# A change to a kernel

A Trainium2 kernel in Tile. Each change is traced through the code before it is run; then its result is given, and at the end why.

## The inputs

From the reference program:

~~~python
kernel_name = 'mk_flamingo_gated_d2_seqx_r4_b9a48d'
~~~

The reference program's inputs, by name, type and shape:

~~~text
x: float32 [16, 112, 256]
ctx_1024: float32 [16, 375, 256]
g_xattn: float32 [2]
g_ffn: float32 [2]
L0_xattn_Wq: float32 [16, 256, 16]
L0_xattn_bq: float32 [16, 16]
L0_xattn_Wk: float32 [16, 256, 16]
L0_xattn_bk: float32 [16, 16]
L0_xattn_Wv: float32 [16, 256, 16]
L0_xattn_bv: float32 [16, 16]
L0_xattn_Wo: float32 [256, 256]
L0_xattn_bo: float32 [256]
L0_ffn_router_w: float32 [256, 14]
L0_ffn_rms_w: float32 [14, 256]
L0_ffn_w1: float32 [14, 256, 512]
L0_ffn_w2: float32 [14, 512, 256]
L0_ffn_rms_w_s: float32 [2, 256]
L0_ffn_w1_s: float32 [2, 256, 512]
L0_ffn_w2_s: float32 [2, 512, 256]
L1_xattn_Wq: float32 [256, 256]
L1_xattn_bq: float32 [256]
L1_xattn_Wk: float32 [256, 256]
L1_xattn_bk: float32 [256]
L1_xattn_Wv: float32 [256, 256]
L1_xattn_bv: float32 [256]
L1_xattn_Wo: float32 [256, 256]
L1_xattn_bo: float32 [256]
L1_ffn_router_w: float32 [4, 256]
L1_ffn_rn_g: float32 [256]
L1_ffn_rn_b: float32 [256]
L1_ffn_w1: float32 [4, 256, 512]
L1_ffn_ln_g: float32 [4, 512]
L1_ffn_ln_b: float32 [4, 512]
L1_ffn_w2: float32 [4, 512, 256]
L1_ffn_on_g: float32 [256]
L1_ffn_on_b: float32 [256]
~~~

## The kernel

This version passes the check below. Parts that the changes do not touch are left out, as marked.

~~~python
from contextlib import ExitStack
import concourse.bass as bass
import concourse.tile as tile
from concourse import mybir
# ... lines 5 to 10 stand in the diff
PSUM = bass.MemoryType.PSUM
P = 128
B, TQ, S, D = 16, 112, 375, 256
KD = D // P
N = B * TQ
NT = N // P
SC = 125
NSC = S // SC
NH, HD = 16, 16
HP = 32
NQ = 4
ER, ES = 14, 2
# ... lines 23 to 28 stand in the diff
_n = 0
# ... lines 30 to 36 stand in the diff
    _n += _w
NCOLS = _n
NROWS = 4 * D + 4
@with_exitstack
# ... lines 41 to 47 stand in the diff
    keep = ctx.enter_context(tc.tile_pool(name="keep", bufs=1))
    wpool = ctx.enter_context(tc.tile_pool(name="wpool", bufs=3))
    work = ctx.enter_context(tc.tile_pool(name="work", bufs=3))
    def bc(ap, shape):
        return ap.unsqueeze(len(ap.shape)).to_broadcast(shape)
    def load(src, shape, name):
        t = const.tile(shape, F32, tag=name, name=name)
# ... lines 55 to 63 stand in the diff
        nc.scalar.dma_start(out=x_sb[:, i : i + 2, :], in_=x_t[:, i : i + 2, :])
    wv0_sb = load(wv0, [P, KD, D], "wv0")
# ... lines 66 to 73 stand in the diff
    wk1_sb = load(wk1, [P, KD, D], "wk1")
    wv1_sb = load(wv1, [P, KD, D], "wv1")
    wo1_sb = load(wo1, [P, KD, D], "wo1")
    def col(name, j=0, n=1):
        c = COLS[name] + j
        return cols_sb[:, c : c + n]
    ident = const.tile([P, P], F32, tag="ident", name="ident")
    make_identity(nc, ident)
    eps = const.tile([P, 2], F32, tag="eps", name="eps")
    nc.vector.memset(eps[:, 0:1], EPS)
    nc.vector.memset(eps[:, 1:2], RMS_EPS)
# ... lines 85 to 90 stand in the diff
    for j, g in enumerate((0, 1, 3, 3)):
        nc.vector.tensor_scalar(
            rowsg[:, j, :], rows_sb[:, j * D : (j + 1) * D], tg[:, g : g + 1], None, ALU.mult
        )
    def stats_of(mv, i, src):
        st = work.tile([P, 6], F32, tag="bnst", name="bnst")
        nc.vector.bn_stats(st, src)
        nc.vector.bn_aggr(mv[:, i, :], st)
    def small(name, w=NT):
        return work.tile([P, w], F32, tag=name, name=name, bufs=2)
    def rstd_of(mv):
        std, rstd = small("std"), small("rstd")
        nc.scalar.activation(std, mv[:, :, 1], AF.Sqrt, bias=eps[:, 0:1])
        nc.vector.reciprocal(rstd, std)
        return rstd
    def again(mv, rstd, which):
        ms, rt, inv = small("ms"), small("rt"), small("inv")
        nc.vector.tensor_mul(ms, rstd, rstd)
        nc.vector.tensor_mul(ms, ms, mv[:, :, 1])
# ... lines 110 to 121 stand in the diff
                )
                for k in range(KD):
                    nc.tensor.transpose(pt[:, k, j, :], xn[:, k * P : (k + 1) * P], ident)
            nc.scalar.copy(
# ... lines 126 to 137 stand in the diff
        nc.vector.tensor_reduce(sm, g, AX.X, ALU.add)
        nc.vector.reciprocal(sm, sm)
# ... lines 140 to 146 stand in the diff
            nc.vector.tensor_reduce(top, left, AX.X, ALU.max)
# ... lines 148 to 168 stand in the diff
        for i in range(NT):
            nc.gpsimd.tensor_add(x_sb[:, i, :], x_sb[:, i, :], rowsg[:, j, :])
    def out_proj(pool, tag, i, oT, wo_sb, g, mv):
        po = pool.tile([P, D], F32, tag=tag, name="po")
        for k in range(KD):
            nc.tensor.matmul(
                po, oT[:, k, i * P : (i + 1) * P], wo_sb[:, k, :],
                start=(k == 0), stop=(k == KD - 1),
            )
        nc.vector.scalar_tensor_tensor(
            x_sb[:, i, :], po, tg[:, g : g + 1], x_sb[:, i, :], ALU.mult, ALU.add
        )
        stats_of(mv, i, x_sb[:, i, :])
    blocks = [(t, min(4, NT - t)) for t in range(0, NT, 4)]
    mv0 = mv_tile("mv0")
    for i in range(NT):
        stats_of(mv0, i, x_sb[:, i, :])
    rstd0 = rstd_of(mv0)
    mv1 = mv_tile("mv1")
    with tc.tile_pool(name="a0", bufs=2) as a0, tc.tile_pool(
        name="a0_s", bufs=2, space=PSUM
    ) as ps_s, tc.tile_pool(name="a0_t", bufs=2, space=PSUM) as ps_t, tc.tile_pool(
        name="a0_mm", bufs=1, space=PSUM
    ) as ps_mm, tc.tile_pool(name="a0_o", bufs=1, space=PSUM) as ps_o:
        oT = keep.tile([P, KD, N], F32, tag="oT", name="oT0")
        xT = keep.tile([P, KD, N], F32, tag="xT", name="xT")
        vas = []
        for j in range(2):
            t = a0.tile([SC, NSC, NH, HP], F32, tag=f"va{j}", name=f"va{j}", bufs=1)
            nc.gpsimd.memset(t, 0.0)
            nc.gpsimd.memset(t[:, :, :, HD : HD + 1], 1.0)
            vas.append(t)
        bqs = a0.tile([P, NQ], F32, tag="bqs", name="bqs", bufs=1)
        nc.vector.tensor_scalar(bqs, col("bq0", 0, NQ), HD**-0.5, None, ALU.mult)
        G = 4
        kts, qts = {}, {}
        def bank(early):
            if early:
                return ps_s.tile([P, 2, 512], F32, tag="s", name="pearly")[:, 0, :]
            return ps_mm.tile([P, 512], F32, tag="mm", name="pmm")
        def keys(b, c, early=False):
            if c == 0:
                kts[b] = a0.tile([P, KD, S], F32, tag="kt", name="kt")
# ... lines 212 to 218 stand in the diff
        def values(b, s0, n, early=False):
            pv = bank(early)[:SC].rearrange("p (j d) -> p j d", d=D)
            for j in range(n):
# ... lines 222 to 228 stand in the diff
                nc.vector.tensor_copy(
                    vas[b % 2][:, s0 + j, :, 0:HD],
                    pv[:, j, :].rearrange("p (h k) -> p h k", k=HD),
                )
        def queries(b0, c, early=False):
            if c == 0:
                qts[b0 // G] = a0.tile([P, NQ, G * TQ], F32, tag="qt", name="qt")
            pq = bank(early)[:, : G * TQ]
            for k in range(KD):
                nc.tensor.matmul(
                    pq, wq0_sb[:, k, c * P : (c + 1) * P],
                    xT[:, k, b0 * TQ : (b0 + G) * TQ],
                    start=(k == 0), stop=(k == KD - 1),
                )
            nc.scalar.activation(
                qts[b0 // G][:, c, :], pq, AF.Identity, bias=bqs[:, c : c + 1], scale=HD**-0.5
            )
        def turned(i, early=False):
            pt = bank(early).rearrange("p (k j t) -> p k j t", k=KD, j=2)
            for j in range(2):
                xn = work.tile([P, D], F32, tag="xn", name="xn")
                nc.vector.tensor_scalar(
                    xn, x_sb[:, i + j, :], mv0[:, i + j, 0:1], rstd0[:, i + j : i + j + 1],
                    ALU.subtract, ALU.mult,
                )
                for k in range(KD):
                    nc.tensor.transpose(pt[:, k, j, :], xn[:, k * P : (k + 1) * P], ident)
                nc.gpsimd.tensor_add(x_sb[:, i + j, :], x_sb[:, i + j, :], rowsg[:, 0, :])
            nc.scalar.copy(
                xT[:, :, i * P : (i + 2) * P], pt.rearrange("p k j t -> p k (j t)")
            )
        def scores(b, c, j0):
            sp = ps_s.tile([P, 2, 512], F32, tag="s", name="sp")
            qt, kt = qts[b // G], kts[b]
            t0 = (b % G) * TQ
            for j in range(2):
                r = (j0 + j) * HP
                nc.tensor.matmul(
                    sp[:TQ, j, :S], qt[r : r + HP, c, t0 : t0 + TQ], kt[r : r + HP, c // 2, :],
# ... lines 268 to 270 left out
            nc.vector.tensor_reduce(mx, sp[:TQ, :, :S], AX.X, ALU.max, negate=True)
            p = a0.tile([TQ, 2, S], F32, tag="p", name="p", bufs=3)
            for j in range(2):
                nc.scalar.activation(p[:, j, :], sp[:TQ, j, :S], AF.Exp, bias=mx[:, j : j + 1])
            return p
        def turn(p):
            pT = a0.tile([SC, 2, NSC * TQ], F32, tag="pT", name="pT", bufs=3)
            for j in range(2):
                pp = ps_t.tile([SC, NSC * TQ], F32, tag="t", name="pp")
                for s in range(NSC):
                    nc.tensor.transpose(
                        pp[:, s * TQ : (s + 1) * TQ], p[:, j, s * SC : (s + 1) * SC],
                        ident[:TQ, :TQ],
# ... lines 284 to 300 left out
        def first_turn(b):
            pt = bank(False)[:TQ].rearrange("p (c m) -> p c m", m=P)
            for c in range(NQ):
                nc.tensor.transpose(pt[:, c, :], outs[b][:, c, :], ident)
            ph = pt.rearrange("p c (j k) -> p (c j) k", k=HP)
            rs = a0.tile([TQ, NH], F32, tag="rs", name="rs")
            nc.vector.reciprocal(rs, ph[:, :, HD])
            o = a0.tile([TQ, NH, HD], F32, tag="o", name="o")
            nc.vector.tensor_tensor(o, ph[:, :, 0:HD], bc(rs, [TQ, NH, HD]), ALU.mult)
            outs[b] = o.rearrange("p h k -> p (h k)")
        def second_turn(b):
            pt = bank(False)[:, : KD * TQ].rearrange("p (k t) -> p k t", k=KD)
            of = outs.pop(b)
            for k in range(KD):
                nc.tensor.transpose(pt[:, k, :], of[:, k * P : (k + 1) * P], ident[:TQ, :TQ])
            for k in range(KD):
                nc.scalar.activation(
                    oT[:, k, b * TQ : (b + 1) * TQ], pt[:, k, :], AF.Identity,
                    bias=col("bv0", k),
                )
        for c in range(KD):
            keys(0, c, True)
        values(0, 0, 2, True)
        values(0, 2, 1, True)
        for i in (0, 2):
            turned(i, True)
        for c in range(NQ):
            queries(0, c, True)
        pairs = [(b, c, j0) for b in range(B) for c in range(NQ) for j0 in (0, 2)]
        NP = NQ * 2
        side = {}
        def at(step, f, *args):
            side.setdefault(step, []).append((f, args))
        def project(i):
            out_proj(ps_mm, "mm", i, oT, wo0_sb, 0, mv1)
# ... lines 336 to 341 stand in the diff
                at(n0 + 4, values, b + 1, 0, 2)
                at(n0 + 5, values, b + 1, 2, 1)
            if b % G == G - 1 and b + 1 < B:
                for c in range(NQ):
                    at(n0 + 4 + c, queries, b + 1, c)
            if b in (0, 1, 3, 5, 6):
                at(n0 + 7 if b != 3 else n0 + 6, turned, {0: 4, 1: 6, 3: 8, 5: 10, 6: 12}[b])
            at(n0 + NP + 3, first_turn, b)
            at(n0 + NP + 5, second_turn, b)
            last_of[b] = n0 + NP + 5
        for i in range(NT):
            b = ((i + 1) * P - 1) // TQ
            at(last_of[b] + 2, project, i)
        turning, applying = None, None
        po = None
        for n in range(len(pairs) + max(side) - len(pairs) + 1):
            if n < len(pairs):
                p = scores(*pairs[n])
            turned_now = (turning[0], turn(turning[1])) if turning is not None else None
            for f, args in side.get(n, ()):
                f(*args)
            if applying is not None:
                b, c, j0 = applying[0]
                if c == 0 and j0 == 0:
                    po = ps_o.tile([P, NQ, TQ], F32, tag="av", name="po")
                apply(b, c, j0, applying[1], po)
                if c == NQ - 1 and j0 == 2:
                    outs[b] = a0.tile([P, NQ, TQ], F32, tag="oS", name="oS")
                    nc.vector.tensor_copy(outs[b], po)
            applying = turned_now
            turning = (pairs[n], p) if n < len(pairs) else None
    rstd1 = rstd_of(mv1)
    rt, inv = again(mv1, rstd1, 1)
    sc1 = small("sc1")
# ... lines 376 to 384 stand in the diff
                nc.tensor.matmul(
                    pr[:, i, :], xT[:, k, i * P : (i + 1) * P], router0_sb[:, k, :],
                    start=(k == 0), stop=(k == KD - 1),
# ... lines 388 to 408 stand in the diff
                for k in range(KD):
                    nc.tensor.matmul(
                        ph[:, : n * P], a[:, k, m * P : (m + 1) * P],
                        xT[:, k, t0 * P : (t0 + n) * P],
                        start=(k == 0), stop=(k == KD - 1),
# ... lines 414 to 420 stand in the diff
                for m in range(KH):
                    nc.tensor.matmul(
# ... lines 423 to 441 stand in the diff
        name="a1_mm", bufs=3, space=PSUM
    ) as ps_mm, tc.tile_pool(name="a1_s", bufs=2, space=PSUM) as ps_s, tc.tile_pool(
        name="a1_o", bufs=1, space=PSUM
    ) as ps_o:
        oT = keep.tile([P, KD, N], F32, tag="oT", name="oT1")
        def keys_values1(b):
            kt = a1.tile([P, KD, S], F32, tag="kt1", name="kt1")
            for c in range(KD):
# ... lines 450 to 456 stand in the diff
            v = a1.tile([SC, NSC, D], F32, tag="v1", name="v1", bufs=3)
            for s in range(NSC):
# ... lines 459 to 465 stand in the diff
            return kt, v
        G = 4
        def queries1(b0):
            qt = a1.tile([P, KD, G * TQ], F32, tag="qt1", name="qt1")
            for c in range(KD):
                pq = ps_mm.tile([P, G * TQ], F32, tag="mm", name="pq1")
                for k in range(KD):
                    nc.tensor.matmul(
                        pq, wq1_sb[:, k, c * P : (c + 1) * P],
                        xT[:, k, b0 * TQ : (b0 + G) * TQ],
                        start=(k == 0), stop=(k == KD - 1),
                    )
                nc.scalar.activation(qt[:, c, :], pq, AF.Identity, bias=col("bq1", c))
            return qt
        def scores1(b, qt, kt):
            ps = ps_s.tile([TQ, S], F32, tag="s", name="ps1")
            t0 = (b % G) * TQ
            for c in range(KD):
                nc.tensor.matmul(
                    ps, qt[:, c, t0 : t0 + TQ], kt[:, c, :],
                    start=(c == 0), stop=(c == KD - 1),
                )
            mx = a1.tile([TQ, 1], F32, tag="mx1", name="mx1")
            nc.vector.tensor_reduce(mx, ps, AX.X, ALU.max, negate=True)
            nc.vector.tensor_scalar(mx, mx, D**-0.5, None, ALU.mult)
            p = a1.tile([TQ, S], F32, tag="p1", name="p1")
            sm = a1.tile([TQ, 1], F32, tag="sm1", name="sm1")
            nc.scalar.activation(p, ps, AF.Exp, bias=mx, scale=D**-0.5, accum_out=sm)
            rs = a1.tile([TQ, 1], F32, tag="rs1", name="rs1")
            nc.vector.reciprocal(rs, sm)
            return p, rs
        def attend1(b, v, p, rs):
            ppT = ps_o.tile([SC, NSC, TQ], F32, tag="pT", name="ppT")
            for s in range(NSC):
                nc.tensor.transpose(ppT[:, s, :], p[:, s * SC : (s + 1) * SC], ident[:TQ, :TQ])
            pT = a1.tile([SC, NSC, TQ], F32, tag="pT1", name="pT1")
            nc.vector.tensor_copy(pT, ppT)
            pa = ps_o.tile([TQ, D], F32, tag="av", name="pa1")
            for s in range(NSC):
                nc.tensor.matmul(
                    pa, pT[:, s, :], v[:, s, :], start=(s == 0), stop=(s == NSC - 1)
                )
            att = a1.tile([TQ, D], F32, tag="att", name="att")
            nc.vector.tensor_scalar(att, pa, rs, None, ALU.mult)
            pt = ps_o.tile([P, KD, TQ], F32, tag="ot", name="pot1")
            for k in range(KD):
                nc.tensor.transpose(pt[:, k, :], att[:, k * P : (k + 1) * P], ident[:TQ, :TQ])
            for k in range(KD):
                cut = slice(b * TQ, (b + 1) * TQ)
# ... lines 515 to 520 stand in the diff
        done = 0
        prev = None
        for b in range(B + 1):
            if b < B:
                kt, v = pending
# ... lines 526 to 531 stand in the diff
                attend1(*prev)
            prev = cur
            while done < NT and (done + 1) * P <= b * TQ:
                out_proj(ps_mm, "mm", done, oT, wo1_sb, 1, mv3)
                done += 1
    rstd3 = rstd_of(mv3)
    _, inv3 = again(mv3, rstd3, 0)
    with tc.tile_pool(name="f1", bufs=2) as f1, tc.tile_pool(
        name="f1_h", bufs=3, space=PSUM
    ) as ps_h, tc.tile_pool(name="f1_t", bufs=3, space=PSUM) as ps_t, tc.tile_pool(
        name="f1_y", bufs=2, space=PSUM
    ) as ps_y:
        xT = transposed(ps_t, "t", mv3, rstd3)
        rg = f1.tile([P, KD, E1], F32, tag="rg", name="rg", bufs=1)
        rb = f1.tile([P, KD, P], F32, tag="rb", name="rb", bufs=1)
        for k in range(KD):
            nc.vector.tensor_scalar(rg[:, k, :], router1_sb[:, k, :], col("rn_g", k), None, ALU.mult)
            nc.vector.tensor_copy(rb[:, k, :], col("rn_b", k).to_broadcast([P, P]))
        pb = ps_h.tile([P, E1], F32, tag="h", name="pb")
        for k in range(KD):
            nc.tensor.matmul(
                pb, rb[:, k, :], router1_sb[:, k, :], start=(k == 0), stop=(k == KD - 1)
            )
        rbias = f1.tile([P, E1], F32, tag="rbias", name="rbias", bufs=1)
        nc.vector.tensor_copy(rbias, pb)
        pr = ps_y.tile([P, NT, E1], F32, tag="y", name="pr1")
        for i in range(NT):
            for k in range(KD):
                nc.tensor.matmul(
                    pr[:, i, :], xT[:, k, i * P : (i + 1) * P], rg[:, k, :],
                    start=(k == 0), stop=(k == KD - 1),
                )
        sh = [P, NT, E1]
# ... lines 565 to 571 stand in the diff
            for e in range(E1):
                a = wpool.tile([P, KD, HID], F32, tag="w1", name="w1b_sb")
                nc.sync.dma_start(out=a, in_=w1b[e].rearrange("(k p) h -> p k h", p=P))
                c = wpool.tile([P, KH, D], F32, tag="w2", name="w2b_sb")
                nc.sync.dma_start(out=c, in_=w2b[e].rearrange("(k p) d -> p k d", p=P))
                for t0, n in blocks:
                    yield e, a, c, t0, n
        def normed(e, a, c, t0, n):
            zs = []
            for j in range(n):
                i = t0 + j
                ph = ps_h.tile([P, HID], F32, tag="h", name="ph1")
                for k in range(KD):
                    nc.tensor.matmul(
                        ph, xT[:, k, i * P : (i + 1) * P], a[:, k, :],
                        start=(k == 0), stop=(k == KD - 1),
                    )
                mvh = f1.tile([P, 1, 2], F32, tag="mvh", name="mvh", bufs=4)
                stats_of(mvh, 0, ph)
                r = f1.tile([P, 1], F32, tag="rh", name="rh", bufs=4)
                nc.scalar.activation(r, mvh[:, 0, 1:2], AF.Sqrt, bias=eps[:, 0:1])
                nc.vector.reciprocal(r, r)
                z = f1.tile([P, HID], F32, tag="z", name="z", bufs=8)
                nc.vector.tensor_scalar(z, ph, mvh[:, 0, 0:1], r, ALU.subtract, ALU.mult)
                zs.append(z)
            return zs
        def output1(e, a, c, t0, n, zs):
            hT = f1.tile([P, KH, 4 * P], F32, tag="hT1", name="hT1")
            for m in range(KH):
                pt = ps_t.tile([P, 4 * P], F32, tag="t", name="ptz")
                for j in range(n):
                    nc.tensor.transpose(
                        pt[:, j * P : (j + 1) * P], zs[j][:, m * P : (m + 1) * P], ident
                    )
                nc.scalar.activation(
                    hT[:, m, : n * P], pt[:, : n * P], AF.Relu,
                    bias=col("ln_b", e * KH + m), scale=col("ln_g", e * KH + m),
                )
            for j in range(n):
                i = t0 + j
                py = ps_y.tile([P, D], F32, tag="y", name="py1")
                for m in range(KH):
                    nc.tensor.matmul(
                        py, hT[:, m, j * P : (j + 1) * P], c[:, m, :],
                        start=(m == 0), stop=(m == KH - 1),
                    )
                gate = gates1[:, i, e : e + 1]
                if e == 0:
                    nc.vector.tensor_scalar(acc[:, i, :], py, gate, None, ALU.mult)
                else:
                    nc.vector.scalar_tensor_tensor(
                        acc[:, i, :], py, gate, acc[:, i, :], ALU.mult, ALU.add
                    )
                if e == E1 - 1:
                    finish(i)
        def finish(i):
            stats_of(mv4, i, acc[:, i, :])
            r = f1.tile([P, 1], F32, tag="rh", name="rf", bufs=4)
            nc.scalar.activation(r, mv4[:, i, 1:2], AF.Sqrt, bias=eps[:, 0:1])
            nc.vector.reciprocal(r, r)
            y = f1.tile([P, D], F32, tag="yf", name="yf", bufs=3)
            nc.vector.tensor_scalar(y, acc[:, i, :], mv4[:, i, 0:1], r, ALU.subtract, ALU.mult)
            nc.gpsimd.tensor_mul(y, y, rowsg[:, 2, :])
            nc.gpsimd.tensor_add(y, y, x_sb[:, i, :])
            nc.sync.dma_start(out=out[i * P : (i + 1) * P, :], in_=y)
        prev = None
        first = True
        for unit in experts1():
            zs = normed(*unit)
            if first:
                add_bias_rows(3)
                first = False
            if prev is not None:
                output1(*prev)
            prev = (*unit, zs)
# ... lines 647 to 653 stand in the diff
    import concourse.bacc as bacc
    from concourse.bass_utils import run_bass_kernel_spmd
    a = {k: np.asarray(v) for k, v in inputs.items()}
    def split(w):
        return w.reshape(KD, P, -1).transpose(1, 0, 2)
    def heads(w):
        return w.transpose(1, 0, 2).reshape(D, NH * HD)
    def slots(w):
        z = np.zeros(w.shape[:-2] + (2, 2, 4, 2, HD), w.dtype)
        v = w.reshape(w.shape[:-2] + (2, 4, 2, HD))
        for u in range(2):
            z[..., u, :, u, :] = v[..., u, :]
        return z.reshape(w.shape[:-2] + (NQ * P,))
# ... lines 667 to 672 stand in the diff
    cols = np.concatenate(
        [
            columns(slots(a["L0_xattn_bq"]), NQ),
            columns(a["L0_xattn_bk"], KD),
            columns(by_slot(a["L0_xattn_bv"].reshape(D)), KD),
# ... lines 678 to 684 stand in the diff
            columns(a["L1_ffn_ln_g"], E1 * KH),
            columns(a["L1_ffn_ln_b"], E1 * KH),
        ],
        axis=1,
    )
    rows = np.concatenate(
        [
            a["L0_xattn_bo"], a["L1_xattn_bo"], a["L1_ffn_on_g"], a["L1_ffn_on_b"],
            a["g_xattn"], a["g_ffn"],
        ]
    )[None]
    laid = {
        "x": a["x"].reshape(N, D),
        "ctxT": a["ctx_1024"].reshape(B, S, KD, P).transpose(3, 0, 2, 1),
        "wq0": split(slots(q0)),
        "wk0": split(heads(a["L0_xattn_Wk"])),
        "wv0": split(heads(a["L0_xattn_Wv"])),
        "wo0": split(by_slot(a["L0_xattn_Wo"])),
        "wq1": split(a["L1_xattn_Wq"].T),
        "wk1": split(a["L1_xattn_Wk"].T),
        "wv1": split(a["L1_xattn_Wv"].T),
        "wo1": split(a["L1_xattn_Wo"].T),
        "cols": cols,
# ... lines 708 to 715 stand in the diff
        "w2b": a["L1_ffn_w2"],
    }
    nc = bacc.Bacc("TRN2", target_bir_lowering=False, num_devices=1)
    arrays, args = {}, []
    for name in _ARGS:
        v = np.ascontiguousarray(laid[name])
        arrays[f"in_{name}_dram"] = v
        args.append(
            nc.dram_tensor(
                f"in_{name}_dram", v.shape, mybir.dt.from_np(v.dtype), kind="ExternalInput"
            ).ap()
        )
    args.append(nc.dram_tensor("out_0_dram", (N, D), F32, kind="ExternalOutput").ap())
    with tile.TileContext(nc) as tc:
        tile_flamingo(tc, *args)
    r = run_bass_kernel_spmd(nc, [arrays], core_ids=[0])
    return r.results[0]["out_0_dram"].reshape(B, TQ, D)
~~~

## The check

Each version is built for the chip and then run in the instruction-level simulator with its race detector on. The run must end, and the outputs must be finite and agree with the reference within bounds. A version can fail by a data race, a semaphore race, a deadlock, NaN or inf, wrong values, a read of memory that it has not written, or a refusal by the build. The simulator fills memory that was never written with NaN and refuses most reads of bytes that still belong to an earlier tile. Tile gives a tile its slot at its first write; tiles of one tag take their slots in the order in which the code first writes them, while other ready work may be reordered; a deadlock over slots is found when the kernel is built. The race detector takes semaphore waits and drains, with what follows from them, as order. Queue order serves between TensorE's matmuls and transposes, except in the row-tile case below; on another engine it does not order a compute instruction's write after an earlier compute instruction's read, whatever the distance. It also counts as data races, when nothing orders them, two engines on one PSUM bank and 32-partition quadrant, reads included; two matmuls from different row tiles of one tiling mode into one bank and quadrant; and two Pool instructions in which different Q7 cores both read or both write the same 16 partitions, the cores being counted from each operand's start partition. A wait on an engine's compute instruction covers its earlier compute instructions. Most reads of SBUF or PSUM bytes last written under another tensor's name are refused, padding included.

## Change 1, to the kernel above

~~~diff
--- before.py
+++ after.py
@@ -5,6 +5,7 @@
 from concourse.masks import make_identity
 from concourse._compat import with_exitstack
 F32 = mybir.dt.float32
+I32 = mybir.dt.int32
 AF = mybir.ActivationFunctionType
 ALU = mybir.AluOpType
 AX = mybir.AxisListType
@@ -23,6 +24,8 @@
 HID = 512
 KH = HID // P
 E1 = 4
+TILES0 = 2 * NT + ER - 1
+WR = KD * HID + KH * D + KD
 EPS = 1e-5
 RMS_EPS = 1.1920929e-07
 COLS = {}
@@ -30,7 +33,7 @@
 for _name, _w in (
     ("bq0", NQ), ("bk0", KD), ("bv0", KD),
     ("bq1", KD), ("bk1", KD), ("bv1", KD),
-    ("rms", (ER + ES) * KD), ("rn_g", KD), ("rn_b", KD),
+    ("rms", ES * KD), ("rn_g", KD), ("rn_b", KD),
     ("ln_g", E1 * KH), ("ln_b", E1 * KH),
 ):
     COLS[_name] = _n
@@ -41,7 +44,7 @@
 def tile_flamingo(
     ctx: ExitStack, tc: tile.TileContext,
     x, ctxT, wq0, wk0, wv0, wo0, wq1, wk1, wv1, wo1, cols, rows,
-    router0, router1, w1, w2, w1s, w2s, w1b, w2b, out,
+    router0, router1, wr, w1s, w2s, w1b, w2b, out,
 ):
     nc = tc.nc
     const = ctx.enter_context(tc.tile_pool(name="const", bufs=1))
@@ -55,9 +58,13 @@
         nc.sync.dma_start(out=t, in_=src)
         return t
     x_sb = keep.tile([P, NT, D], F32, tag="x", name="x_sb")
-    ctx_sb = keep.tile([P, B, KD, S], F32, tag="ctx", name="ctx_sb")
     x_t = x.rearrange("(i p) d -> p i d", p=P)
-    nc.sync.dma_start(out=ctx_sb[:, 0], in_=ctxT[:, 0])
+    ctx_pool = ctx.enter_context(tc.tile_pool(name="ctxp", bufs=4))
+    ctxs = {}
+    def context(b):
+        ctxs[b] = ctx_pool.tile([P, KD, S], F32, tag="ctx", name="ctx_sb")
+        nc.sync.dma_start(out=ctxs[b], in_=ctxT[:, b])
+    context(0)
     wk0_sb = load(wk0, [P, KD, D], "wk0")
     cols_sb = load(cols, [P, NCOLS], "cols")
     for i in range(0, NT, 2):
@@ -66,8 +73,7 @@
     wq0_sb = load(wq0, [P, KD, NQ * P], "wq0")
     rows_sb = load(rows.to_broadcast([P, NROWS]), [P, NROWS], "rows")
     wo0_sb = load(wo0, [P, KD, D], "wo0")
-    for b in range(1, B):
-        nc.sync.dma_start(out=ctx_sb[:, b], in_=ctxT[:, b])
+    context(1)
     router0_sb = load(router0, [P, KD, ER], "router0")
     router1_sb = load(router1, [P, KD, E1], "router1")
     wq1_sb = load(wq1, [P, KD, D], "wq1")
@@ -85,6 +91,27 @@
     revi = const.tile([P, ER], F32, tag="revi", name="revi")
     for e in range(ER):
         nc.gpsimd.memset(revi[:, e : e + 1], float(ER - e))
+    ones = const.tile([P, P], F32, tag="ones", name="ones")
+    nc.gpsimd.memset(ones, 1.0)
+    below = const.tile([P, P], F32, tag="below", name="below")
+    nc.gpsimd.affine_select(
+        out=below, in_=ones, pattern=[[1, P]], compare_op=ALU.is_gt, fill=0.0, base=0,
+        channel_multiplier=-1,
+    )
+    marks_i = const.tile([P, 48], I32, tag="marks_i", name="marks_i")
+    nc.gpsimd.iota(marks_i, pattern=[[1, 48]], base=0, channel_multiplier=0)
+    marks = const.tile([P, 48], F32, tag="marks", name="marks")
+    nc.vector.tensor_copy(marks, marks_i)
+    full_marks = const.tile([P, NT], F32, tag="fmarks", name="full_marks")
+    nc.vector.tensor_scalar(full_marks, marks[:, :NT], float(P), None, ALU.mult)
+    dram = ctx.enter_context(tc.tile_pool(name="dram", bufs=1, space=bass.MemoryType.DRAM))
+    xg = dram.tile([TILES0 * P, D], F32, tag="xg", name="xg")
+    yg = dram.tile([TILES0 * P, D], F32, tag="yg", name="yg")
+    zeros = const.tile([P, D], F32, tag="zeros", name="zeros")
+    nc.gpsimd.memset(zeros, 0.0)
+    nc.gpsimd.dma_start(
+        out=xg.rearrange("(p a) d -> p a d", p=P), in_=zeros.unsqueeze(1).to_broadcast([P, TILES0, D])
+    )
     tg = const.tile([P, 4], F32, tag="tg", name="tg")
     nc.scalar.activation(tg, rows_sb[:, 4 * D : 4 * D + 4], AF.Tanh)
     rowsg = const.tile([P, 4, D], F32, tag="rowsg", name="rowsg")
@@ -110,12 +137,15 @@
         nc.scalar.activation(rt, ms, AF.Sqrt, bias=eps[:, which : which + 1])
         nc.vector.reciprocal(inv, rt)
         return rt, inv
-    def transposed(pool, tag, mv, scale):
+    def transposed(pool, tag, mv, scale, kept=None):
         xT = keep.tile([P, KD, N], F32, tag="xT", name="xT")
         for i in range(0, NT, 2):
             pt = pool.tile([P, KD, 2, P], F32, tag=tag, name="ptx")
             for j in range(2):
-                xn = work.tile([P, D], F32, tag="xn", name="xn")
+                if kept is None:
+                    xn = work.tile([P, D], F32, tag="xn", name="xn")
+                else:
+                    xn = kept[:, i + j, :]
                 nc.vector.tensor_scalar(
                     xn, x_sb[:, i + j, :], mv[:, i + j, 0:1], scale[:, i + j : i + j + 1],
                     ALU.subtract, ALU.mult,
@@ -126,12 +156,12 @@
                 xT[:, :, i * P : (i + 2) * P], pt.rearrange("p k j t -> p k (j t)")
             )
         return xT
-    def top2_gates(logits, e, tiny, scale):
+    def top2(pool, logits, e, tiny, scale):
         sh = [P, NT, e]
         def full(name):
-            return work.tile(sh, F32, tag=f"{name}{e}", name=name, bufs=1)
+            return pool.tile(sh, F32, tag=f"{name}{e}", name=name, bufs=1)
         m, sm = small("m"), small("sm")
-        g, tmp, oh, ohs = full("g"), full("tmp"), full("oh"), full("ohs")
+        g, tmp = full("g"), full("tmp")
         nc.vector.tensor_reduce(m, logits, AX.X, ALU.max)
         nc.vector.tensor_tensor(g, logits, bc(m, sh), ALU.subtract)
         nc.scalar.activation(g, g, AF.Exp)
@@ -140,7 +170,7 @@
         nc.vector.tensor_tensor(g, g, bc(sm, sh), ALU.mult)
         left = g
         rev = revi[:, ER - e : ER].unsqueeze(1).to_broadcast(sh)
-        tops = []
+        tops, ohs = [], []
         for r in range(2):
             top, first = small(f"top{r}"), small(f"first{r}")
             tops.append(top)
@@ -148,21 +178,77 @@
             nc.vector.tensor_tensor(tmp, left, bc(top, sh), ALU.is_equal)
             nc.vector.tensor_tensor(tmp, tmp, rev, ALU.mult)
             nc.vector.tensor_reduce(first, tmp, AX.X, ALU.max)
-            dst = ohs if r == 0 else oh
-            nc.vector.tensor_tensor(dst, tmp, bc(first, sh), ALU.is_equal)
+            oh = full(f"oh{r}")
+            ohs.append(oh)
+            nc.vector.tensor_tensor(oh, tmp, bc(first, sh), ALU.is_equal)
             if r == 0:
                 left = full("left")
-                nc.vector.scalar_tensor_tensor(left, ohs, -2.0, g, ALU.mult, ALU.add)
-        nc.vector.tensor_add(ohs, ohs, oh)
+                nc.vector.scalar_tensor_tensor(left, oh, -2.0, g, ALU.mult, ALU.add)
         nc.vector.tensor_add(sm, tops[0], tops[1])
         nc.vector.tensor_scalar(sm, sm, tiny, None, ALU.add)
         nc.vector.reciprocal(sm, sm)
         if scale is not None:
             nc.vector.tensor_scalar(sm, sm, scale, None, ALU.mult)
-        gates = work.tile(sh, F32, tag=f"gates{e}", name="gates", bufs=1)
-        nc.vector.tensor_mul(gates, g, ohs)
-        nc.vector.tensor_tensor(gates, gates, bc(sm, sh), ALU.mult)
-        return gates
+        gates = pool.tile([P, NT, 2], F32, tag=f"gates{e}", name="gates", bufs=1)
+        for r in range(2):
+            nc.vector.tensor_mul(gates[:, :, r], tops[r], sm)
+        return ohs, gates
+    def places(wk, pool, tag, ohs, e, n):
+        sh = [P, NT, e]
+        def full(name, shape=sh, dtype=F32):
+            return wk.tile(shape, dtype, tag=f"{name}{e}", name=name, bufs=1)
+        both = full("both")
+        nc.vector.tensor_add(both, ohs[0], ohs[1])
+        flat = both.rearrange("p i e -> p (i e)")
+        ptot = pool.tile([P, NT, e], F32, tag=tag, name="ptot")
+        nc.tensor.matmul(ptot.rearrange("p i e -> p (i e)"), ones, flat, start=True, stop=True)
+        pin = pool.tile([P, NT, e], F32, tag=tag, name="pin")
+        nc.tensor.matmul(pin.rearrange("p i e -> p (i e)"), below, flat, start=True, stop=True)
+        run = full("run")
+        nc.vector.tensor_copy(run, ptot)
+        step = 1
+        while step < NT:
+            more = full(f"run{step}")
+            nc.vector.tensor_copy(more[:, :step, :], run[:, :step, :])
+            nc.vector.tensor_add(more[:, step:, :], run[:, step:, :], run[:, :-step, :])
+            run = more
+            step *= 2
+        fill = full("fill", [P, e, NT])
+        count = run[:, NT - 1, :]
+        nc.vector.tensor_tensor(
+            fill, bc(count, [P, e, NT]), full_marks.unsqueeze(1).to_broadcast([P, e, NT]), ALU.is_gt
+        )
+        own = full("own", [P, e])
+        nc.vector.tensor_reduce(own, fill, AX.X, ALU.add)
+        ends = own
+        step = 1
+        while step < e:
+            more = full(f"ends{step}", [P, e])
+            nc.vector.tensor_copy(more[:, :step], ends[:, :step])
+            nc.vector.tensor_add(more[:, step:], ends[:, step:], ends[:, :-step])
+            ends = more
+            step *= 2
+        past = full("past", [P, n, e])
+        nc.vector.tensor_tensor(
+            past, ends.unsqueeze(1).to_broadcast([P, n, e]), bc(marks[:, :n], [P, n, e]), ALU.is_le
+        )
+        owner = full("owner", [P, n])
+        nc.vector.tensor_reduce(owner, past, AX.X, ALU.add)
+        owner_i = full("owner_i", [P, n], I32)
+        nc.vector.tensor_scalar(owner_i, owner, float(e - 1), None, ALU.min)
+        base = full("base", [P, e])
+        nc.vector.tensor_sub(base, ends, own)
+        nc.vector.tensor_scalar(base, base, float(P), None, ALU.mult)
+        nc.vector.tensor_sub(run, run, ptot)
+        nc.vector.tensor_add(run, run, pin)
+        nc.vector.tensor_tensor(run, run, base.unsqueeze(1).to_broadcast(sh), ALU.add)
+        at = full("at", [P, NT, 2])
+        for r in range(2):
+            nc.vector.tensor_mul(both, ohs[r], run)
+            nc.vector.tensor_reduce(at[:, :, r], both, AX.X, ALU.add)
+        at_i = full("at_i", [P, NT, 2], I32)
+        nc.vector.tensor_copy(at_i, at)
+        return at_i, owner_i
     def mv_tile(name):
         return work.tile([P, NT, 2], F32, tag="mv", name=name, bufs=2)
     def add_bias_rows(j):
@@ -212,7 +298,7 @@
             pk = bank(early)[:, :S]
             for k in range(KD):
                 nc.tensor.matmul(
-                    pk, wk0_sb[:, k, c * P : (c + 1) * P], ctx_sb[:, b, k, :],
+                    pk, wk0_sb[:, k, c * P : (c + 1) * P], ctxs[b][:, k, :],
                     start=(k == 0), stop=(k == KD - 1),
                 )
             nc.scalar.activation(kts[b][:, c, :], pk, AF.Identity, bias=col("bk0", c))
@@ -222,7 +308,7 @@
                 s = s0 + j
                 for k in range(KD):
                     nc.tensor.matmul(
-                        pv[:, j, :], ctx_sb[:, b, k, s * SC : (s + 1) * SC], wv0_sb[:, k, :],
+                        pv[:, j, :], ctxs[b][:, k, s * SC : (s + 1) * SC], wv0_sb[:, k, :],
                         start=(k == 0), stop=(k == KD - 1),
                     )
             for j in range(n):
@@ -336,6 +422,8 @@
         last_of = {}
         for b in range(B):
             n0 = b * NP
+            if b + 2 < B:
+                at(n0, context, b + 2)
             if b + 1 < B:
                 at(n0 + 2, keys, b + 1, 0)
                 at(n0 + 3, keys, b + 1, 1)
@@ -376,9 +464,12 @@
     nc.vector.tensor_mul(sc1, rstd1, inv)
     mv2 = mv_tile("mv2")
     with tc.tile_pool(name="f0", bufs=3) as f0, tc.tile_pool(
-        name="f0_h", bufs=4, space=PSUM
-    ) as ps_h, tc.tile_pool(name="f0_y", bufs=4, space=PSUM) as ps_y:
-        xT = transposed(ps_y, "y", mv1, sc1)
+        name="f0_h", bufs=3, space=PSUM
+    ) as ps_h, tc.tile_pool(name="f0_y", bufs=3, space=PSUM) as ps_y, tc.tile_pool(
+        name="f0_x", bufs=2, space=PSUM
+    ) as ps_x:
+        xn_all = keep.tile([P, NT, D], F32, tag="oT", name="xn_all")
+        xT = transposed(ps_y, "y", mv1, sc1, xn_all)
         pr = ps_h.tile([P, NT, ER], F32, tag="h", name="pr")
         for i in range(NT):
             for k in range(KD):
@@ -388,21 +479,16 @@
                 )
         lg = f0.tile([P, NT, ER], F32, tag="lg", name="lg", bufs=1)
         nc.vector.tensor_tensor(lg, pr, bc(rt, [P, NT, ER]), ALU.mult)
-        gates = top2_gates(lg, ER, 1e-9, tg[:, 2:3])
-        def experts0():
-            for e in list(range(ER, ER + ES)) + list(range(ER)):
-                s1, s2 = (w1[e], w2[e]) if e < ER else (w1s[e - ER], w2s[e - ER])
-                a = wpool.tile([P, KD, HID], F32, tag="w1", name="w1_sb")
-                nc.sync.dma_start(out=a, in_=s1.rearrange("(k p) h -> p k h", p=P))
-                c = wpool.tile([P, KH, D], F32, tag="w2", name="w2_sb")
-                nc.sync.dma_start(out=c, in_=s2.rearrange("(k p) d -> p k d", p=P))
-                for k in range(KD):
-                    nc.gpsimd.tensor_scalar(
-                        a[:, k, :], a[:, k, :], col("rms", e * KD + k), None, ALU.mult
-                    )
-                for t0, n in blocks:
-                    yield e, a, c, t0, n
-        def hidden0(e, a, c, t0, n):
+        ohs, gates = top2(f0, lg, ER, 1e-9, tg[:, 2:3])
+        def shared_weights(e):
+            a = wpool.tile([P, KD, HID], F32, tag="w1", name="w1_sb")
+            nc.sync.dma_start(out=a, in_=w1s[e].rearrange("(k p) h -> p k h", p=P))
+            c = wpool.tile([P, KH, D], F32, tag="w2", name="w2_sb")
+            nc.sync.dma_start(out=c, in_=w2s[e].rearrange("(k p) d -> p k d", p=P))
+            for k in range(KD):
+                nc.gpsimd.tensor_scalar(a[:, k, :], a[:, k, :], col("rms", e * KD + k), None, ALU.mult)
+            return a, c
+        def hidden0(a, c, t0, n):
             hT = f0.tile([P, KH, 4 * P], F32, tag="hT", name="hT")
             for m in range(KH):
                 ph = ps_h.tile([P, 4 * P], F32, tag="h", name="ph")
@@ -414,7 +500,7 @@
                     )
                 nc.scalar.activation(hT[:, m, : n * P], ph[:, : n * P], AF.Silu)
             return hT
-        def output0(e, a, c, t0, n, hT):
+        def output0(a, c, t0, n, hT):
             for j in range(n):
                 i = t0 + j
                 py = ps_y.tile([P, D], F32, tag="y", name="py")
@@ -423,19 +509,95 @@
                         py, hT[:, m, j * P : (j + 1) * P], c[:, m, :],
                         start=(m == 0), stop=(m == KH - 1),
                     )
-                gate = gates[:, i, e : e + 1] if e < ER else tg[:, 2:3]
                 nc.vector.scalar_tensor_tensor(
-                    x_sb[:, i, :], py, gate, x_sb[:, i, :], ALU.mult, ALU.add
-                )
-                if e == ER - 1:
-                    stats_of(mv2, i, x_sb[:, i, :])
+                    x_sb[:, i, :], py, tg[:, 2:3], x_sb[:, i, :], ALU.mult, ALU.add
+                )
+        def routed_in(t):
+            w = f0.tile([P, WR], F32, tag="wr", name="wr_sb", bufs=4)
+            e = nc.values_load(
+                owner_i[0:1, t : t + 1], engines=[mybir.EngineType.SP], min_val=0, max_val=ER - 1
+            )
+            nc.sync.dma_start(out=w, in_=wr[bass.ds(e, 1)].rearrange("o p w -> p (o w)"))
+            g = f0.tile([P, D], F32, tag="xg", name="xg_sb")
+            nc.scalar.dma_start(out=g, in_=xg[t * P : (t + 1) * P, :])
+            px = ps_x.tile([P, KD, P], F32, tag="x", name="px")
+            xgT = f0.tile([P, KD, P], F32, tag="xgT", name="xgT")
+            for k in range(KD):
+                nc.tensor.transpose(px[:, k, :], g[:, k * P : (k + 1) * P], ident)
+            for k in range(KD):
+                nc.vector.tensor_scalar(
+                    xgT[:, k, :], px[:, k, :], w[:, WR - KD + k : WR - KD + k + 1], None, ALU.mult
+                )
+            return w, xgT
+        def routed_hidden(w, xgT):
+            a = w[:, : KD * HID].rearrange("p (k h) -> p k h", k=KD)
+            ph = ps_h.tile([P, KH, P], F32, tag="h", name="phr")
+            for m in range(KH):
+                for k in range(KD):
+                    nc.tensor.matmul(
+                        ph[:, m, :], a[:, k, m * P : (m + 1) * P], xgT[:, k, :],
+                        start=(k == 0), stop=(k == KD - 1),
+                    )
+            hT = f0.tile([P, KH, P], F32, tag="hTr", name="hTr")
+            nc.scalar.activation(hT, ph, AF.Silu)
+            return hT
+        def routed_out(t, w, hT):
+            c = w[:, KD * HID : KD * HID + KH * D].rearrange("p (k d) -> p k d", k=KH)
+            py = ps_y.tile([P, D], F32, tag="y", name="pyr")
+            for m in range(KH):
+                nc.tensor.matmul(py, hT[:, m, :], c[:, m, :], start=(m == 0), stop=(m == KH - 1))
+            y = f0.tile([P, D], F32, tag="yr", name="yr")
+            nc.vector.tensor_copy(y, py)
+            nc.sync.dma_start(out=yg[t * P : (t + 1) * P, :], in_=y)
+        units = []
+        for e in range(ES):
+            a, c = shared_weights(e)
+            units += [(a, c, t0, n) for t0, n in blocks]
+        first, rest = units[: len(blocks) + 1], units[len(blocks) + 1 :]
         prev = None
-        for unit in experts0():
+        for n, unit in enumerate(first):
+            hT = hidden0(*unit)
+            if n == 0:
+                at_i, owner_i = places(f0, ps_x, "x", ohs, ER, TILES0)
+                for i in range(NT):
+                    for r in range(2):
+                        nc.gpsimd.indirect_dma_start(
+                            out=xg, out_offset=bass.IndirectOffsetOnAxis(ap=at_i[:, i, r : r + 1], axis=0),
+                            in_=xn_all[:, i, :], in_offset=None,
+                        )
+            if prev is not None:
+                output0(*prev)
+            prev = (*unit, hT)
+        output0(*prev)
+        ready = routed_in(0)
+        prev = None
+        for t in range(TILES0):
+            w, xgT = ready
+            if t + 1 < TILES0:
+                ready = routed_in(t + 1)
+            hT = routed_hidden(w, xgT)
+            if prev is not None:
+                routed_out(*prev)
+            prev = (t, w, hT)
+        routed_out(*prev)
+        prev = None
+        for unit in rest:
             hT = hidden0(*unit)
             if prev is not None:
                 output0(*prev)
             prev = (*unit, hT)
         output0(*prev)
+        for i in range(NT):
+            for r in range(2):
+                y = f0.tile([P, D], F32, tag="yb", name="yb", bufs=4)
+                nc.gpsimd.indirect_dma_start(
+                    out=y, out_offset=None, in_=yg,
+                    in_offset=bass.IndirectOffsetOnAxis(ap=at_i[:, i, r : r + 1], axis=0),
+                )
+                nc.vector.scalar_tensor_tensor(
+                    x_sb[:, i, :], y, gates[:, i, r : r + 1], x_sb[:, i, :], ALU.mult, ALU.add
+                )
+            stats_of(mv2, i, x_sb[:, i, :])
     rstd2 = rstd_of(mv2)
     mv3 = mv_tile("mv3")
     with tc.tile_pool(name="a1", bufs=2) as a1, tc.tile_pool(
@@ -450,7 +612,7 @@
                 pk = ps_mm.tile([P, S], F32, tag="mm", name="pk1")
                 for k in range(KD):
                     nc.tensor.matmul(
-                        pk, wk1_sb[:, k, c * P : (c + 1) * P], ctx_sb[:, b, k, :],
+                        pk, wk1_sb[:, k, c * P : (c + 1) * P], ctxs[b][:, k, :],
                         start=(k == 0), stop=(k == KD - 1),
                     )
                 nc.scalar.activation(kt[:, c, :], pk, AF.Identity, bias=col("bk1", c))
@@ -459,7 +621,7 @@
                 pv = ps_mm.tile([SC, D], F32, tag="mm", name="pv1")
                 for k in range(KD):
                     nc.tensor.matmul(
-                        pv, ctx_sb[:, b, k, s * SC : (s + 1) * SC], wv1_sb[:, k, :],
+                        pv, ctxs[b][:, k, s * SC : (s + 1) * SC], wv1_sb[:, k, :],
                         start=(k == 0), stop=(k == KD - 1),
                     )
                 nc.vector.tensor_copy(v[:, s, :], pv)
@@ -515,6 +677,8 @@
                 nc.vector.scalar_tensor_tensor(
                     oT[:, k, cut], pt[:, k, :], col("bv1", k), xT[:, k, cut], ALU.add, ALU.add
                 )
+        context(0)
+        context(1)
         pending = keys_values1(0)
         xT = transposed(ps_mm, "mm", mv2, rstd2)
         add_bias_rows(1)
@@ -526,6 +690,8 @@
                 if b % G == 0:
                     qt = queries1(b)
                 cur = (b, v, *scores1(b, qt, kt))
+            if b + 2 < B:
+                context(b + 2)
             if b + 1 < B:
                 pending = keys_values1(b + 1)
             if prev is not None:
@@ -565,7 +731,12 @@
         lg = f1.tile(sh, F32, tag="lg1", name="lg1", bufs=1)
         nc.vector.tensor_tensor(lg, pr, bc(inv3, sh), ALU.mult)
         nc.vector.tensor_tensor(lg, lg, rbias.unsqueeze(1).to_broadcast(sh), ALU.add)
-        gates1 = top2_gates(lg, E1, 1e-8, None)
+        ohs, tops = top2(f1, lg, E1, 1e-8, None)
+        gates1 = f1.tile(sh, F32, tag="gates1", name="gates1", bufs=1)
+        more1 = f1.tile(sh, F32, tag="more1", name="more1", bufs=1)
+        nc.vector.tensor_tensor(gates1, ohs[0], bc(tops[:, :, 0], sh), ALU.mult)
+        nc.vector.tensor_tensor(more1, ohs[1], bc(tops[:, :, 1], sh), ALU.mult)
+        nc.vector.tensor_add(gates1, gates1, more1)
         acc = f1.tile([P, NT, D], F32, tag="acc", name="acc", bufs=1)
         mv4 = mv_tile("mv4")
         def experts1():
@@ -647,7 +818,7 @@
         output1(*prev)
 _ARGS = [
     "x", "ctxT", "wq0", "wk0", "wv0", "wo0", "wq1", "wk1", "wv1", "wo1", "cols", "rows",
-    "router0", "router1", "w1", "w2", "w1s", "w2s", "w1b", "w2b",
+    "router0", "router1", "wr", "w1s", "w2s", "w1b", "w2b",
 ]
 def kernel(**inputs):
     import numpy as np
@@ -667,6 +838,8 @@
     def by_slot(w):
         v = w.reshape((2, 4, 2, HD) + w.shape[1:])
         return v.swapaxes(1, 2).reshape(w.shape)
+    def rows_of(w):
+        return w.reshape(w.shape[0], -1, P, w.shape[2]).transpose(0, 2, 1, 3).reshape(w.shape[0], P, -1)
     def columns(v, w):
         return v.reshape(w, P).T
     q0 = a["L0_xattn_Wq"].transpose(1, 0, 2)
@@ -678,7 +851,6 @@
             columns(a["L1_xattn_bq"], KD),
             columns(a["L1_xattn_bk"], KD),
             columns(a["L1_xattn_bv"], KD),
-            columns(a["L0_ffn_rms_w"], ER * KD),
             columns(a["L0_ffn_rms_w_s"], ES * KD),
             columns(a["L1_ffn_rn_g"], KD),
             columns(a["L1_ffn_rn_b"], KD),
@@ -708,8 +880,10 @@
         "rows": rows,
         "router0": split(a["L0_ffn_router_w"]),
         "router1": split(a["L1_ffn_router_w"].T),
-        "w1": a["L0_ffn_w1"],
-        "w2": a["L0_ffn_w2"],
+        "wr": np.concatenate(
+            [rows_of(a["L0_ffn_w1"]), rows_of(a["L0_ffn_w2"]), rows_of(a["L0_ffn_rms_w"][..., None])],
+            axis=2,
+        ),
         "w1s": a["L0_ffn_w1_s"],
         "w2s": a["L0_ffn_w2_s"],
         "w1b": a["L1_ffn_w1"],
~~~

### Trace

1. Diff in order.
 - `I32`, `TILES0 = 2*14+14-1 = 41`, `WR = 1024+1024+2 = 2050`; the `rms` columns shrink to `ES*KD`; arguments `w1, w2` become `wr`.
 - The resident `ctx_sb` (48000 B per partition) becomes pool `ctxp`, 4 slots of 3000 B, with `context(b)` loads.
 - New constants `ones`, `below`, `marks_i`, `marks`, `full_marks`, `zeros`; DRAM tiles `xg`, `yg` of 5248 rows; a zero fill of `xg`.
 - `transposed` may write into `kept`; `top2` returns one-hots and two gate columns; `places` is new.
 - `keys`, `values`, `keys_values1` read `ctxs[b]`.
 - f0: PSUM pools 3+3+2, `xn_all` on tag `oT`, shared experts, 28 scatters, 41 routed tiles, 28 gathers.
 - f1: `gates1` is rebuilt from one-hots. Host: `rows_of` and the packing of `wr`.

2. Context slots. At step n0 of batch b, `context(b + 2)` runs, while `keys, b + 1` starts at n0+2. Batches 0 and 1 are loaded before the loop; b=0 loads 2, b=2 loads 4 into batch 0's slot, whose readers ran in the prologue; b=13 loads 15, read from step 14*8+2. Could a load wait on a reader written later? With four slots the evicted batch is b-2, read before n0 of b-2. In a1, `context(0)`, `context(1)` precede `keys_values1(0)`, and `context(b + 2)` precedes `keys_values1(b + 1)`. There is no cycle, and each name is written before it is read.

3. `below`. `affine_select` keeps 1 where j - p > 0, so row k, column m is 1 for k < m. The matmul with `below` as stationary operand gives out[m] = count of earlier partitions: an exclusive count. `ones` gives the tile's total on all partitions. Outputs are 14*14*4 = 784 B, one bank each, in the two `x` slots; `start=True, stop=True` is correct for a single matmul.

4. Scan over 14 tiles: steps 1, 2, 4, 8. `more[:, :step]` and `more[:, step:]` cover all 14, from a different tile each time. Tags are `run14`, `run114`, `run214`, `run414`, `run814`: do any coincide, with bufs=1? None do, nor do `ends114` to `ends814`, `oh014`, `oh114`. `count` is read through `fill` before `run` changes in place, and Tile tracks that WAR.

5. Tile assignment. `fill` counts m in 0..13 with count > 128m, which is ceil(count/128); an expert has at most 1792 rows, 14 tiles, so the marks suffice. The sum of ceilings is at most 28+13 = 41. `past` counts experts whose end is <= t, giving the owner; tiles past the end give 14, clipped to 13 by `ALU.min`. `marks[:, :41]` fits 48. Position = base*128 + inclusive - total + earlier partitions. Each Vector operation has one PSUM input. Integers stay below 5248, so fp32 is exact and conversion to I32 is too.

6. Can one scatter repeat a row? Within one (i, r), two tokens with the same expert differ in `pin`; different experts differ in base. Across r, a token's experts differ because `left` subtracts 2 from the first winner. Indices are unique, as the Trainium skill's DMA page demands for a scatter. `tmp` holds rev or zero and `first` is at least 1, so `is_equal` gives a clean one-hot.

7. Memory before reads. `xg` rows without a token are read by `routed_in`: the zero DMA covers (128, 41, 256), exactly all 5248 rows, from `zeros` memset before it. It makes 5248 runs of 1 KiB, about 328 per engine, small against the Pool carveout. Every one of the 41 `yg` blocks is written before the gathers read `yg`. The DMA page says queue order does not order DMA data; these are Tile tiles, so completion semaphores join zero fill, scatters, `xg` loads, `yg` stores and gathers.

8. `xn_all` takes the single `oT` slot after `oT0`, whose last readers are the projections in the a0 loop. Its readers are transposes and scatters; `oT1` is first written in `attend1`, later in the code. The order holds. Its values, (x-mean)*sc1, are those that previously fed `xT`.

9. Routed loop. `wr` needs tiles t-1, t, t+1 live, and has 4 slots. The load for t=3 takes the fourth; t=4 reuses tile 0's, freed by `routed_out(0)`, written in trip 1, before trip 3 calls `routed_in(4)`. `xg`, `xgT`, `hTr`, `yr` have 3. `px` follows `ptot` and `pin`, read last in `places`. t=40 is closed by the trailing `routed_out`. PSUM: 3+3+2 = 8 banks; `phr` fills 2048 B, its four groups running one after another.

10. Weight packing. `rows_of(w1)` gives (14,128,1024) with k outer, matching `a`; w2 the same with KH; rms lands at 2048+k, which is `WR - KD + k`. Scaling `xgT` on feature partitions equals scaling the rows of W1. Is `"o p w -> p (o w)"` groupable, with o stepping 262400? o has size 1, so the flattening is well defined; the Trainium skill does not say how the library treats it. `values_load` on SP reads `owner_i` after Tile's wait; register use over 41 loads cannot be counted from the lines.

11. Shared units: 4 blocks per expert, 8 units, `first` 5 and `rest` 3. Both weight pairs stay live in 2 of 3 slots. `prev` is flushed, then reset. Shared output uses `tg[:, 2:3]`; routed gates carry it through `scale`. In the last loop each `x_sb[:, i, :]` gets both additions, then `stats_of`.

12. Space in f0, with 32-byte padding. const 30176; keep 43008; ctx 12032; wpool 24576; work about 4960: 114752. f0: small tiles 13856, hT 24576, wr 32896, xg 3072, xgT 3072, hTr 6144, yr 3072, yb 4096: 90784. Total 205536 against about 208 KiB: about 7,300 B remain. f1 gains a few small tiles but inherits 36000 B from the context.

13. f1 gates: `oh0*top0 + oh1*top1` with both normalised equals the old masked product. The shapes [P,14,4] match.

14. No fault found. The riskiest access is the load of `xg` after the scatters: unscattered rows are closed by the zero DMA over `TILES0`, and order by Tile's dependency on the DRAM tile. What remains is builder behaviour on the register-indexed `wr` load and a tight SBUF. The forecast is that it passes.

Verdict before the run: it passes the check (chance of passing: 76 in 100).

### Result

The version passed the check. It also gave the right result on a Trainium2 chip.

## Why change 1 passed

A near version produced NaN or inf:

~~~text
NonfiniteError: xg_141 has 17152 nan elements, 52.34375%
~~~

From that version to this one:

~~~diff
--- before.py
+++ after.py
@@ -108,4 +108,9 @@
     xg = dram.tile([TILES0 * P, D], F32, tag="xg", name="xg")
     yg = dram.tile([TILES0 * P, D], F32, tag="yg", name="yg")
+    zeros = const.tile([P, D], F32, tag="zeros", name="zeros")
+    nc.gpsimd.memset(zeros, 0.0)
+    nc.gpsimd.dma_start(
+        out=xg.rearrange("(p a) d -> p a d", p=P), in_=zeros.unsqueeze(1).to_broadcast([P, TILES0, D])
+    )
     tg = const.tile([P, 4], F32, tag="tg", name="tg")
     nc.scalar.activation(tg, rows_sb[:, 4 * D : 4 * D + 4], AF.Tanh)
~~~

The easiest place to break is the load `in_=xg[t * P : (t + 1) * P, :]` in `routed_in`. The 28 indirect scatters write 14 * 128 * 2 = 3584 distinct rows of `xg`, while the 41 tiles read 5248. So 1664 rows are read that no scatter writes, wherever the tokens go: the tails of partly filled expert tiles and any tile past the last expert.

What keeps this right is `nc.gpsimd.dma_start(out=xg.rearrange("(p a) d -> p a d", p=P), in_=zeros...)`. Its 128 * 41 rows of 256 are the whole tensor. Tile orders it before the scatters and loads because `xg` is a Tile DRAM tile.

The near version lacks only `zeros`, its memset and this DMA. Its message names `xg_141`: 17152 NaN elements at 52.34375%, which is 17152 of 32768, one 128 by 256 tile. That is 67 rows of 256 unwritten and 61 filled.

The deciding rule is the check's: memory never written is filled with NaN. The filler rows' results land in `yg` rows that no `at_i` index names. On a chip the near version was not run; it would read stale bytes there. Whether a stale NaN or inf could spread to good rows through the identity transpose is not shown.

The trace in hindsight. The forecast was right. Step 7 decided it: it asked who writes the `xg` rows without a token and closed that with the zero DMA over 128 by 41 rows of 256, the lines the near version lacks. The recounts agree, among them 41 tiles, 8 PSUM banks, const 30176 B, f0 90784 B, total 205536 B and about 7,300 B left. Step 10 left to the library the `"o p w -> p (o w)"` view and the registers for 41 `values_load` calls; the pass settles both for this build. Step 12's tight space is settled as well. Step 8 placed the first write of `oT1` in `attend1`, whose printed line `oT[:, k, cut]` supports it.

To carry over. When dense per-expert work is replaced by a scatter into padded tiles that are then read whole, count the rows scattered against the rows read, and find the write that covers the difference before the first read.
